# A change to a kernel

A Trainium2 kernel in raw Bass for eight cores. Each change is traced through the code before it is run; then its result is given, and at the end why.

## The inputs

From the reference program:

~~~python
kernel_name = 'mk_decoder_postln_d1_seqx_r8_474e57'
~~~

The reference program's inputs, by name, type and shape, before any split over the cores:

~~~text
x: float32 [8, 128, 512]
ctx_4096: float32 [8, 128, 512]
L0_attn_Wq: float32 [512, 512]
L0_attn_Wk: float32 [512, 128]
L0_attn_Wv: float32 [512, 128]
L0_attn_Wo: float32 [512, 512]
L0_xattn_Wq: float32 [512, 4096]
L0_xattn_Wk: float32 [512, 512]
L0_xattn_Wv: float32 [512, 512]
L0_xattn_Wo: float32 [4096, 512]
L0_ffn_gate_w: float32 [8, 512]
L0_ffn_base_w: float32 [512, 512]
L0_ffn_base_b: float32 [512]
L0_ffn_lora_A: float32 [8, 16, 512]
L0_ffn_lora_B: float32 [8, 512, 16]
~~~

## The kernel

This version passes the check below. Parts that the changes do not touch are left out, as marked.

~~~python
import itertools
from contextlib import ExitStack
import numpy as np
import concourse.bass as bass
from concourse import mybir
F32 = mybir.dt.float32
F32R = mybir.dt.float32r
BF16 = mybir.dt.bfloat16
U32 = mybir.dt.uint32
ALU = mybir.AluOpType
ACT = mybir.ActivationFunctionType
AX_X = mybir.AxisListType.X
NCORES = 8
P = 128
B, T, D = 8, 128, 512
C = D // P
H, KV, HD = 32, 8, 16
GS = H // KV
HALF = HD // 2
KD = KV * HD
NS = KV
QUAD = 2 * HD
XH, XG, XD = 32, 4, 128
HB = 4
QBLOCKS = XH // HB
BLOCK_G = XH // XG // HB
NU = XH // 2
XSCALE = float(XD) ** -0.5
KEYS = 2 * T
E, R, TOPK = 8, 16, 2
ER = E * R
SCALING = 2.0
EPS = 1e-5
MASKED = -1e30
BIAS_ROWS = 3
C_COS, C_SIN, C_NSIN, C_IOTA = 0, HD, HD + HALF, HD + 2 * HALF
C_N = C_IOTA + E
XK, XV = 0, 1
def q_block(b):
    return 2 + b if b < 3 else 2 * b
def o_block(b):
    return 5 + 2 * b if b < QBLOCKS - 2 else 2 + QBLOCKS + b
BASE = 2 + 2 * QBLOCKS
LORA = BASE + 1
NW = LORA + 1
AG = ER + E
RAWS, SPLITS = 4, 6
EARLY = 4
OUT_SLOTS = 4
OUT_HALVES = [0] + [2] * 6 + [1] * 5 + [3] * 3 + [2]
def decoder(nc, x, xt_in, context, sa_wq, sa_wkv, sa_wo, stream, lora, base_b, table, out):
    with ExitStack() as ctx:
        def sbuf(name, shape, dt=F32, scope=ctx):
            return scope.enter_context(nc.sbuf_tensor(name, shape, dt))
        def sem(name):
            return ctx.enter_context(nc.semaphore(name))
        bank = [ctx.enter_context(nc.psum_tensor(f"bank{i}", [P, 512], F32)) for i in range(8)]
        ident = sbuf("ident", [P, P])
        identb = sbuf("identb", [P, P], BF16)
        maskb = sbuf("maskb", [P, P], BF16)
        consts = sbuf("consts", [P, C_N])
        ones = sbuf("ones", [1, P])
        x1 = sbuf("x1", [P, D])
        y = sbuf("y", [P, D])
        xth = sbuf("xth", [P, C, T], F32R)
        xtl = sbuf("xtl", [P, C, T], F32R)
        stats = sbuf("stats", [P, 2, 6])
        meanvar = sbuf("meanvar", [P, 3, 2])
        rms = sbuf("rms", [P, 3, 3])
        squares = sbuf("squares", [P, 3])
        shift = sbuf("shift", [P, 1])
        eps = sbuf("eps", [P, 1])
        unread = sbuf("unread", [P, 6])
        raw = [sbuf(f"raw{i}", [P, C, D]) for i in range(RAWS)]
        wh = [sbuf(f"wh{i}", [P, C, D], F32R) for i in range(EARLY)]
        wl = [sbuf(f"wl{i}", [P, C, D], F32R) for i in range(EARLY)]
        cx_raw = sbuf("cx_raw", [P, C, T])
        cxh = sbuf("cxh", [P, C, T], F32R)
        cxl = sbuf("cxl", [P, C, T], F32R)
        kraw = sbuf("kraw", [P, D])
        kh = sbuf("kh", [P, XG, KEYS], F32R)
        kl = sbuf("kl", [P, XG, KEYS], F32R)
        vh = sbuf("vh", [P, 2, XG, XD], F32R)
        vl = sbuf("vl", [P, 2, XG, XD], F32R)
        sa = ExitStack()
        wkv = sbuf("wkv", [P, C, 2 * KD], F32, sa)
        wo = sbuf("wo", [P, C, D], F32, sa)
        xt = sbuf("xt", [P, C, T], F32, sa)
        rot2 = sbuf("rot2", [P, 4, H // 2, HD], F32, sa)
        qrot = sbuf("qrot", [P, 2, D // 2], F32, sa)
        kpad = sbuf("kpad", [P, 2, 2, NS // 2, 2, HD], F32, sa)
        qt = sbuf("qt", [P, C, T], F32, sa)
# ... lines 93 to 109 left out
        xp = sbuf("xp", [P, 2, 2, KEYS], F32, xa)
        xpth = sbuf("xpth", [P, 2, 2, 2 * T], F32R, xa)
        xptl = sbuf("xptl", [P, 2, 2, 2 * T], F32R, xa)
        xoh = sbuf("xoh", [P, OUT_SLOTS, 2 * T], F32R, xa)
        xol = sbuf("xol", [P, OUT_SLOTS, 2 * T], F32R, xa)
        xmax = sbuf("xmax", [P, 2, 2], F32, xa)
        xsum = sbuf("xsum", [P, 2, 2, 2], F32, xa)
# ... lines 117 to 136 left out
        wq_in = [sem(f"wq_in{part}") for part in range(4)]
        raw_in = [sem(f"raw_in{s}") for s in range(RAWS)]
        first_keys_in, first_values_in = sem("first_keys_in"), sem("first_values_in")
        bias_in, stored = sem("bias_in"), sem("stored")
        w_hi, w_hi_pool, w_split = sem("w_hi"), sem("w_hi_pool"), sem("w_split")
        xt_landed, k_ready, v_ready, q_ready = (sem(n) for n in ("xt_landed", "k_ready", "v_ready", "q_ready"))
        roped_k, roped_q, v_copied = sem("roped_k"), sem("roped_q"), sem("v_copied")
        kt_ready, kt_copied, qt_ready, qt_copied = (sem(n) for n in ("kt_ready", "kt_copied", "qt_ready", "qt_copied"))
        s_ready, max_set, exp_done = (sem(n) for n in ("s_ready", "max_set", "exp_done"))
        pt_ready, pt_copied, pt_copied_dve = (sem(n) for n in ("pt_ready", "pt_copied", "pt_copied_dve"))
        sum_ready, at_ready = sem("sum_ready"), sem("at_ready")
        at_copied, proj_ready = sem("at_copied"), sem("proj_ready")
        cx_hi, cx_split = sem("cx_hi"), sem("cx_split")
        x1_ready, x1t_ready, x1_hi, x1_split = (sem(n) for n in ("x1_ready", "x1t_ready", "x1_hi", "x1_split"))
        k_done, k_copied, kx_ready, k_hi, k_split = (sem(n) for n in ("k_done", "k_copied", "kx_ready", "k_hi", "k_split"))
        v_done, v_hi, v_split = sem("v_done"), sem("v_hi"), sem("v_split")
        xq_done, xq_copied, xqt_ready, xq_hi, xq_split = (
            sem(n) for n in ("xq_done", "xq_copied", "xqt_ready", "xq_hi", "xq_split"))
        xs_done, xmax_set, xexp_done, xp_normed = (sem(n) for n in ("xs_done", "xmax_set", "xexp_done", "xp_normed"))
        xpt_ready, xpt_hi, xpt_split = sem("xpt_ready"), sem("xpt_hi"), sem("xpt_split")
        xo_ready, xo_hi, xo_split, xout_done = (sem(n) for n in ("xo_ready", "xo_hi", "xo_split", "xout_done"))
        x2_ready, x2t_ready = sem("x2_ready"), sem("x2t_ready")
        x2t_copied = [sem(f"x2t_copied{a}") for a in range(2)]
        base_skip, bias_set = sem("base_skip"), sem("bias_set")
        std_set, std_ready, std_copied, spread_set = (sem(n) for n in ("std_set", "std_ready", "std_copied", "spread_set"))
        ag_ready, top_set, top_exp, wlow_set = (sem(n) for n in ("ag_ready", "top_set", "top_exp", "wlow_set"))
        lw_ready, lw_copied, ff_ready, out_set = (sem(n) for n in ("lw_ready", "lw_copied", "ff_ready", "out_set"))
        var_ready, sd_ready, ff_done, left_set = (sem(n) for n in ("var_ready", "sd_ready", "ff_done", "left_set"))
        dve_chain = sem("dve_chain")
        block = ctx.enter_context(nc.Block())
        QB, KEYB, VALB, QTB, KTB = bank[0:2], bank[6], bank[0], (bank[5], bank[1]), (bank[0], bank[6])
        SC, WO_ACC = bank[2:6], bank[7]
        KB, VB, KXB, X1B = (bank[4], bank[0]), bank[1], bank[2], (bank[3], bank[5])
        XS, XPT, XO, XQT, XQ, XY = bank[0:2], bank[2:4], bank[4], bank[5], bank[6], bank[7]
        WARM_START, WARM_NORM = 6, 6
        X2B, FFB, AGB, LWB, IDLE = bank[0:2], bank[2:4], bank[4], bank[5], bank[6]
        def PT(w):
            return bank[6] if w % 2 == 0 else bank[0]
        def SUM(c):
            return (bank[1] if c < C - 1 else bank[3])[:, 0:T]
        def AT(c):
            return bank[1][:, T:2 * T] if c < 2 else bank[2][:, 0:T] if c == 2 else bank[5][:, 0:T]
        DVE_WAVES = (1, 3, 5)
        ACT_WAVES = [w for w in range(NS) if w not in DVE_WAVES]
        def PT_COPIED(w):
            if w in DVE_WAVES:
                return pt_copied_dve, DVE_WAVES.index(w) + 1
            return pt_copied, ACT_WAVES.index(w) + 1
        def chunked(ap):
            return ap[:, :].rearrange("p (c n) -> p c n", c=C)
        def flat(ap):
            return ap.rearrange("p a b -> p (a b)")
        def raw_count(n):
            return 16 * (n // RAWS + 1)
        HALVES = [slice(a * (D // 2), (a + 1) * (D // 2)) for a in range(2)]
        def piece(tile, n, j):
            return tile[n % len(tile)][:, j, :]
        def base_rows(c):
            return raw[BASE % RAWS][:, c, :]
        def lora_rows():
            return flat(raw[LORA % RAWS][:])[:, 0:D]
        def gate_rows(c):
            return flat(raw[LORA % RAWS][:])[:, D + c * AG:D + (c + 1) * AG]
        PIECES = [(n, j) for n in range(BASE) for j in range(C)]
        POOL_PIECES = [(n, j) for n in (XK, XV) for j in range(C)]
        ACT_PIECES = [piece for piece in PIECES if piece not in POOL_PIECES]
        def piece_no(n, j):
            return n * C + j + 1
        def HIGH_SET(n, j):
            if (n, j) in POOL_PIECES:
                return w_hi_pool, POOL_PIECES.index((n, j)) + 1
            return w_hi, ACT_PIECES.index((n, j)) + 1
        @block.sync
        def _(sp):
            def query_weights(a, half):
                chunks = slice(half * C // 2, (half + 1) * C // 2)
                sp.dma_start(wq[:, a, chunks, :], sa_wq[a, :, chunks, :]).then_inc(wq_in[2 * a + half], 16)
            sp.dma_start(xt[:], xt_in).then_inc(xt_landed, 16)
            query_weights(0, 0)
            sp.dma_start(consts[:], table).then_inc(consts_in, 16)
            query_weights(0, 1)
            sp.dma_start(wkv[:, :, 0:KD], sa_wkv[:, :, 0:KD]).then_inc(wk_in, 16)
            sp.wait_ge(wq_in[0], 16)
            query_weights(1, 0)
            sp.wait_ge(wq_in[1], 16)
# ... lines 222 to 225 left out
            for n in range(NW):
# ... lines 227 to 233 left out
                elif n == XV:
                    sp.dma_start(wo[:], sa_wo).then_inc(wo_in, 16)
                    sp.dma_start(raw[n][:, 0:C // 2, :], stream[n][:, 0:C // 2, :]).then_inc(first_values_in, 16)
                    sp.dma_start(raw[n][:, C // 2:, :], stream[n][:, C // 2:, :]).then_inc(raw_in[n], 16)
                else:
                    sp.dma_start(raw[n % RAWS][:], stream[n]).then_inc(raw_in[n % RAWS], 16)
                if n == BASE:
# ... lines 241 to 247 left out
        def _(pool):
# ... lines 249 to 268 left out
            for n, j in PIECES:
                if (n, j) in POOL_PIECES:
                    if j < C // 2:
                        pool.wait_ge(first_keys_in if n == XK else first_values_in, 16)
                    else:
                        pool.wait_ge(raw_in[n], 16)
                    pool.tensor_copy(piece(wh, n, j), piece(raw, n, j)).then_inc(w_hi_pool, 1)
# ... lines 276 to 295 left out
        def _(pe):
            def transpose_blocks(dst, srcs):
                for j, s in enumerate(srcs):
                    last = pe.transpose(dst[:, j * P:(j + 1) * P], s, ident[:])
                return last
            def passes(lh, ll, rh, rl):
                return [(ll, rh), (lh, rl), (lh, rh)]
            def run(o, ops, first=True, last=True):
                for i, (l, r) in enumerate(ops):
                    mm = pe.matmul(o, l, r, start=(first and i == 0), stop=(last and i == len(ops) - 1),
                                   skip_group_check=True)
                return mm
            def times_block(sh, sl, n, chunks=range(C)):
                ops = []
                for c in chunks:
                    ops += passes(sh[:, c, :], sl[:, c, :], wh[n % SPLITS][:, c, :], wl[n % SPLITS][:, c, :])
                return ops
            def warm_up(n, unread_bank=bank[4]):
                column, row = (nc.const_aps.tensor(1.0, [P, width], BF16) for width in (1, 512))
                for _ in range(n):
                    pe.matmul(unread_bank[0:1, :], column, row, start=True, stop=True)
            def project_q(a, chunks):
                if a == 0 and chunks[0] == 0:
                    pe.wait_ge(xt_landed, 16)
                for c in chunks:
                    if c % (C // 2) == 0:
                        pe.wait_ge(wq_in[2 * a + c // (C // 2)], 16)
                    mm = pe.matmul(QB[a][:, 0:D // 2], xt[:, c, :], wq[:, a, c, :],
                                   start=(c == 0), stop=(c == C - 1), skip_group_check=True)
                    if c == C - 1:
                        mm.then_inc(q_ready, 1)
            def project_k():
                pe.wait_ge(wk_in, 16)
                for c in range(C):
                    mm = pe.matmul(KEYB[:, 0:KD], xt[:, c, :], wkv[:, c, 0:KD], start=(c == 0), stop=(c == C - 1),
                                   skip_group_check=True)
                mm.then_inc(k_ready, 1)
            def project_v():
                pe.wait_ge(wv_in, 16)
                pe.wait_ge(kt_copied, 1)
                for c in range(C):
                    mm = pe.matmul(VALB[:, 0:KD], xt[:, c, :], wkv[:, c, KD:2 * KD], start=(c == 0), stop=(c == C - 1),
                                   skip_group_check=True)
                mm.then_inc(v_ready, 1)
            def add_x(chunks):
                for c in chunks:
                    pe.matmul(WO_ACC[:, c * P:(c + 1) * P], xt[:, c, :], ident[:], start=(c == 0), stop=False,
                              skip_group_check=True)
            def transpose_k(half):
                pe.wait_ge(roped_k, half + 1)
                transpose_blocks(KTB[half], [kpad[:, half, e].rearrange("p r e d -> p (r e d)") for e in range(2)])\
                    .then_inc(kt_ready, 1)
            def transpose_q(half):
                pe.wait_ge(roped_q, half + 1)
                transpose_blocks(QTB[half], [qrot[:, half, j * P:(j + 1) * P] for j in range(2)]).then_inc(qt_ready, 1)
            def masked(waves):
                for w in waves:
                    if w >= NS // 2:
                        pe.wait_ge(exp_done, w - NS // 2 + 1)
                    elif w == NS // 2 - 1:
                        pe.wait_ge(qt_copied, 1)
                    pe.matmul(SC[w % (NS // 2)][:], identb[:], maskb[:].unsqueeze(1).to_broadcast([P, GS, T]),
                              start=True, stop=False, skip_group_check=True)
            def scores(half, slots):
                pe.wait_ge(kt_copied, half + 1)
                pe.wait_ge(qt_copied, half + 1)
                for j in range(2):
                    for r in slots:
                        rows = slice(r * QUAD, (r + 1) * QUAD)
                        mm = pe.matmul(SC[r][:, 2 * j * T:2 * (j + 1) * T], qt[rows, 2 * half + j, :], kt[rows, half, :],
                                       start=False, stop=(j == 1), skip_group_check=True)
                        if j == 1:
                            mm.then_inc(s_ready, 1)
            def transpose_probs(w):
                pe.wait_ge(exp_done, w + 1)
                if w == 0:
                    pe.wait_ge(kt_copied, 2)
                elif w == 1:
                    pe.wait_ge(v_copied, 1)
                elif w >= 2:
                    pe.wait_ge(*PT_COPIED(w - 2))
                transpose_blocks(PT(w), [probs[:, w % 2, j, :] for j in range(GS)]).then_inc(pt_ready, 1)
            def by_quadrant(o, c, stationary):
                for e in range(2):
                    for quad in range(4):
                        w, i = 2 * c + quad // 2, 2 * (quad % 2) + e
                        mm = pe.matmul(o[quad * QUAD:(quad + 1) * QUAD, 0:T], stationary(w, (1 - e) * HD),
                                       pt[:, w % 4, i, :], start=(e == 0), stop=(e == 1), skip_group_check=True)
                return mm
            def weigh_values(c):
# ... lines 386 to 398 left out
            def project_out(c):
                pe.wait_ge(at_copied, c + 1)
                if c == 0:
                    pe.wait_ge(wo_in, 16)
                mm = pe.matmul(WO_ACC[:], attn_t[:, c, :], wo[:, c, :], start=False, stop=(c == C - 1),
                               skip_group_check=True)
                if c == C - 1:
                    mm.then_inc(proj_ready, 1)
            def project_keys(src, chunks=range(C)):
                for c in chunks:
                    if src == 0:
                        if c == 0:
                            pe.wait_ge(exp_done, NS - 1)
                        pe.wait_ge(cx_split, 1)
                        pe.wait_ge(w_split, piece_no(XK, c))
                    else:
                        pe.wait_ge(x1_split, 2)
                    mm = run(KB[src][:], times_block(*((cxh, cxl), (xth, xtl))[src], XK, (c,)), c == 0, c == C - 1)
                    if c == C - 1:
                        mm.then_inc(k_done, 1)
            def project_values(src, chunks=range(C)):
                for c in chunks:
                    if src == 0:
                        if c == 0:
                            pe.wait_ge(at_copied, C)
                        pe.wait_ge(w_split, piece_no(XV, c))
                    elif c == 0:
                        pe.wait_ge(v_split, 1)
                    mm = run(VB[:], times_block(*((cxh, cxl), (xth, xtl))[src], XV, (c,)), c == 0, c == C - 1)
                    if c == C - 1:
                        mm.then_inc(v_done, 1)
            def transpose_keys(src):
                pe.wait_ge(k_copied, src + 1)
                if src == 0:
                    pe.wait_ge(at_copied, C)
                else:
                    pe.wait_ge(k_split, 1)
                transpose_blocks(KXB, [kraw[:, g * XD:(g + 1) * XD] for g in range(XG)]).then_inc(kx_ready, 1)
            def transpose_x1():
                for a in range(2):
                    pe.wait_ge(x1_ready, a + 1)
                    transpose_blocks(X1B[a], [x1[:, c * P:(c + 1) * P] for c in (2 * a, 2 * a + 1)]).then_inc(x1t_ready, 1)
            def project_queries(b, halves=(0, 1)):
                n = q_block(b)
                for half in halves:
                    pe.wait_ge(w_split, piece_no(n, 2 * half + 1))
                    if half == 0:
                        if b == 0:
                            pe.wait_ge(x1_split, 2)
                            pe.wait_ge(at_copied, C)
                        else:
                            pe.wait_ge(xq_copied, b)
                    mm = run(XQ[:], times_block(xth, xtl, n, range(2 * half, 2 * half + 2)), half == 0, half == 1)
                    if half == 1:
                        mm.then_inc(xq_done, 1)
            def transpose_queries(b):
                pe.wait_ge(xq_copied, b + 1)
                if b >= 1:
                    pe.wait_ge(xq_split, b)
                transpose_blocks(XQT, [qraw[:, j * XD:(j + 1) * XD] for j in range(HB)]).then_inc(xqt_ready, 1)
            def cross_scores(u):
                b, g = u // 2, u // 2 // BLOCK_G
                if u % 2 == 0:
                    pe.wait_ge(xq_split, b + 1)
                if u == 0:
                    pe.wait_ge(k_split, 2)
                elif u == 1:
                    pe.wait_ge(v_split, 2)
                else:
                    pe.wait_ge(xp_normed, u - 1)
                for j in range(2):
                    h = 2 * (u % 2) + j
                    mm = run(XS[u % 2][:, j * KEYS:(j + 1) * KEYS],
                             passes(xqh[:, b % 2, h, :], xql[:, b % 2, h, :], kh[:, g, :], kl[:, g, :]))
                mm.then_inc(xs_done, 1)
            def cross_transpose(u):
                pe.wait_ge(xp_normed, u + 1)
                if u >= 2:
                    pe.wait_ge(xpt_split, u - 1)
                transpose_blocks(XPT[u % 2], [xp[:, u % 2, j, s * T:(s + 1) * T] for s in range(2) for j in range(2)])\
                    .then_inc(xpt_ready, 1)
            def cross_values(u):
                g = u // 2 // BLOCK_G
                pe.wait_ge(xpt_hi, u + 1)
                if u >= 1:
                    pe.wait_ge(xo_split, u)
                ops = []
                for s in range(2):
                    ops += [(vl[:, s, g, :], xpth[:, u % 2, s, :]), (vh[:, s, g, :], xpth[:, u % 2, s, :])]
                run(XO[:, 0:2 * T], ops, True, False)
                pe.wait_ge(xpt_split, u + 1)
                run(XO[:, 0:2 * T], [(vh[:, s, g, :], xptl[:, u % 2, s, :]) for s in range(2)], False, True)\
                    .then_inc(xo_ready, 1)
            def cross_out(u, heads=(0, 1)):
                n, slot = o_block(u // 2), u % OUT_SLOTS
                pe.wait_ge(xo_hi, u + 1)
                if u % 2 == 0:
                    pe.wait_ge(w_split, piece_no(n, C - 1))
                high, low = [], []
                for j in heads:
                    cols, h = slice(j * T, (j + 1) * T), 2 * (u % 2) + j
                    high += [(xoh[:, slot, cols], wl[n % SPLITS][:, h, :]), (xoh[:, slot, cols], wh[n % SPLITS][:, h, :])]
                    low += [(xol[:, slot, cols], wh[n % SPLITS][:, h, :])]
                run(XY[:], high, (u, heads[0]) == (0, 0), False)
                pe.wait_ge(xo_split, u + 1)
                mm = run(XY[:], low, False, (u, heads[-1]) == (NU - 1, 1))
                if heads[-1] == 1:
                    mm.then_inc(xout_done, 1)
            next_half = itertools.count()
            def cross_outs(count):
                while count:
                    u, j = divmod(next(next_half), 2)
                    if j == 0 and count >= 2:
                        next(next_half)
                        cross_out(u)
                        count -= 2
                    else:
                        cross_out(u, (j,))
                        count -= 1
            warm_up(WARM_START)
            pe.wait_ge(made, 5)
            masked(range(NS // 2 - 1))
            project_q(0, (0, 1))
            add_x((0, 1))
            project_q(0, (2, 3))
            add_x((2, 3))
            project_k()
            transpose_q(0)
            project_q(1, (0,))
            masked((NS // 2 - 1,))
            transpose_k(0)
            project_q(1, (1,))
            scores(0, range(NS // 2))
            transpose_k(1)
            project_q(1, (2, 3))
# ... lines 534 to 542 left out
            masked((6, 7))
            scores(1, (2, 3))
            transpose_probs(4)
            weigh_values(1)
            transpose_probs(5)
            project_out(0)
            transpose_probs(6)
            transpose_probs(7)
            weigh_values(2)
            weigh_values(3)
            project_out(1)
            project_out(2)
            project_out(3)
            project_keys(0)
            project_values(0, (0,))
            transpose_x1()
            project_values(0, (1, 2, 3))
            project_keys(1)
            transpose_keys(0)
            project_queries(0)
            transpose_keys(1)
            project_values(1, (0,))
            transpose_queries(0)
            project_values(1, (1, 2, 3))
            cross_scores(0)
            project_queries(1)
            cross_scores(1)
            for u in range(NU):
                b = u // 2 + 2
                if u == 0:
                    cross_transpose(0)
                if u % 2 == 0 and b - 1 < QBLOCKS:
                    transpose_queries(b - 1)
                if 1 <= u < NU - 1:
                    cross_scores(u + 1)
                if u == NU - 1:
                    cross_outs(2)
                if u >= 1:
                    cross_transpose(u)
                if b < QBLOCKS:
                    project_queries(b, (u % 2,))
                cross_outs(OUT_HALVES[u])
                cross_values(u)
                if u == NU - 1:
                    pe.matmul(XY[:], ident[:], x1[:], start=False, stop=False, skip_group_check=True)
            cross_outs(2)
            pe.wait_ge(xpt_split, NU)
            pe.wait_ge(raw_in[LORA % RAWS], raw_count(LORA))
            pe.wait_ge(base_skip, C)
            warm_up(WARM_NORM, IDLE)
            for a in range(2):
                pe.wait_ge(x2_ready, a + 1)
                transpose_blocks(X2B[a], [x1[:, c * P:(c + 1) * P] for c in (2 * a, 2 * a + 1)]).then_inc(x2t_ready, 1)
            for c in range(C):
                if c % 2 == 0:
                    pe.wait_ge(x2t_copied[c // 2], 1)
                mm = pe.matmul(AGB[:, 0:AG], x2t[:, c, :], gate_rows(c), start=(c == 0), stop=(c == C - 1))
            mm.then_inc(ag_ready, 1)
            for c in range(C):
                if c == C - 1:
                    pe.wait_ge(wlow_set, 1)
                    pe.transpose(LWB[:, 0:T], wlow[:], ident[:]).then_inc(lw_ready, 1)
                for a in range(2):
                    pe.matmul(FFB[a][:, 0:D // 2], x2t[:, c, :], base_rows(c)[:, HALVES[a]], start=(c == 0), stop=False,
                              skip_group_check=True)
            pe.wait_ge(std_set, 1)
            pe.transpose(IDLE[0:BIAS_ROWS, 0:T], std_cols[:].bitcast(F32), ident[:]).then_inc(std_ready, 1)
            pe.wait_ge(lw_copied, 1)
            for a in range(2):
                pe.matmul(FFB[a][:, 0:D // 2], lw[:], lora_rows()[:, HALVES[a]], start=False, stop=False,
                          skip_group_check=True)
            pe.wait_ge(std_copied, 1)
            pe.wait_ge(bias_set, 6)
            for a in range(2):
                pe.matmul(FFB[a][:, 0:D // 2], std_rows[:], bias_rows[:, HALVES[a]], start=False, stop=True,
                          skip_group_check=True).then_inc(ff_ready, 1)
        @block.scalar
        def _(act):
            pieces = iter(ACT_PIECES)
            def copy(o, i, scale=1.0):
                return act.activation(o, i, ACT.Copy, scale=scale)
            def weights_high(count):
                for _ in range(count):
                    n, j = next(pieces, (None, None))
                    if n is None:
                        return
                    if j == 0:
                        act.wait_ge(raw_in[n % RAWS], raw_count(n))
                        if n == EARLY:
                            act.wait_ge(proj_ready, 1)
                        if n >= SPLITS:
                            act.wait_ge(*LAST_USE(n - SPLITS))
                    copy(piece(wh, n, j), piece(raw, n, j)).then_inc(w_hi, 1)
            def LAST_USE(n):
                if n == XK:
                    return k_done, 2
                if n == XV:
                    return v_done, 2
                for b in range(QBLOCKS):
                    if n == q_block(b):
                        return xq_done, b + 1
                    if n == o_block(b):
                        return xout_done, 2 * b + 2
            def exponentials(g):
                act.wait_ge(max_set, g + 1)
                if g >= 2:
                    act.wait_ge(pt_ready, g - 1)
                for i in range(GS):
                    last = act.activation(probs[:, g % 2, i, :], SC[g % len(SC)][:, i * T:(i + 1) * T], ACT.Exp,
                                          bias=smax[:, g % len(SC), i:i + 1])
                last.then_inc(exp_done, 1)
            def keys_in_blocks():
                for half in range(2):
                    act.wait_ge(kt_ready, half + 1)
                    copy(kt[:, half, :], KTB[half][:, 0:2 * T]).then_inc(kt_copied, 1)
            def queries_scaled(half):
                act.wait_ge(qt_ready, half + 1)
                copy(qt[:, 2 * half:2 * half + 2, :], QTB[half][:, 0:2 * T].rearrange("p (c n) -> p c n", c=2), HD ** -0.5)\
                    .then_inc(qt_copied, 1)
            def probs_copy(g):
                act.wait_ge(pt_ready, g + 1)
                if g >= 4:
                    act.wait_ge(at_ready, g // 2 - 1)
                copy(pt[:, g % 4], chunked(PT(g))).then_inc(pt_copied, 1)
            def keys_copy(src):
                act.wait_ge(k_done, src + 1)
                if src == 1:
                    act.wait_ge(kx_ready, 1)
                copy(kraw[:], KB[src][:]).then_inc(k_copied, 1)
            def keys_high(src):
                act.wait_ge(kx_ready, src + 1)
                copy(kh[:, :, src * T:(src + 1) * T], chunked(KXB)).then_inc(k_hi, 1)
            def values_high(src):
                act.wait_ge(v_done, src + 1)
                copy(vh[:, src], chunked(VB)).then_inc(v_hi, 1)
            def queries_copy(b):
                act.wait_ge(xq_done, b + 1)
                if b >= 1:
                    act.wait_ge(xqt_ready, b)
                copy(qraw[:], XQ[:], XSCALE).then_inc(xq_copied, 1)
            def queries_high(b):
                act.wait_ge(xqt_ready, b + 1)
                if b >= 2:
                    act.wait_ge(xs_done, 2 * (b - 1))
                copy(xqh[:, b % 2], chunked(XQT)).then_inc(xq_hi, 1)
            def cross_exp(u):
                act.wait_ge(xmax_set, u + 1)
                for j in range(2):
                    s = XS[u % 2][:, j * KEYS:(j + 1) * KEYS]
                    last = act.activation(s, s, ACT.Exp, bias=xmax[:, u % 2, j:j + 1],
                                          accum_out=xsum[:, u % 2, 0, j:j + 1])
                last.then_inc(xexp_done, 1)
            def cross_pt_high(u):
                act.wait_ge(xpt_ready, u + 1)
                if u >= 2:
                    act.wait_ge(xo_ready, u - 1)
                copy(xpth[:, u % 2], XPT[u % 2][:, :].rearrange("p (s n) -> p s n", s=2)).then_inc(xpt_hi, 1)
            brought = iter(range(6))
            def bring_table(function):
                i = next(brought)
                act.activation(unread[:, i:i + 1], eps[:], function)
            def deviation(k):
                act.wait_ge(var_ready, k + 1)
                act.activation(rms[:, k, 0:1], meanvar[:, k, 1:2], ACT.Sqrt, bias=eps[:] if k < 2 else spread[:, 2:3])\
                    .then_inc(sd_ready, 1)
            def rows_high(banks, ready, done):
                for a in range(2):
                    act.wait_ge(ready, a + 1)
                    copy(xth[:, 2 * a:2 * a + 2, :], banks[a][:, 0:2 * T].rearrange("p (c n) -> p c n", c=2)).then_inc(done, 1)
            act.wait_ge(made, 13)
            bring_table(ACT.Exp)
            queries_scaled(0)
            keys_in_blocks()
            exponentials(0)
            exponentials(1)
            probs_copy(0)
            exponentials(2)
            exponentials(3)
            probs_copy(2)
            exponentials(4)
            exponentials(5)
            probs_copy(4)
            exponentials(6)
            exponentials(7)
            probs_copy(6)
            probs_copy(7)
            bring_table(ACT.Sqrt)
            weights_high(4)
            deviation(0)
            weights_high(2)
            keys_copy(0)
            rows_high(X1B, x1t_ready, x1_hi)
            weights_high(2)
            values_high(0)
            bring_table(ACT.Exp)
            weights_high(2)
            keys_high(0)
            keys_copy(1)
# ... lines 741 to 750 left out
            weights_high(1)
            for u in range(NU):
                b = u // 2 + 2
                if u == 0:
# ... lines 755 to 757 left out
                if u >= 1:
                    cross_pt_high(u)
                if u + 1 < NU:
                    cross_exp(u + 1)
                if u % 2 == 1 and b < QBLOCKS:
# ... lines 763 to 785 left out
        def _(dve):
            chain = [0]
            def link(ins):
                chain[0] += 1
                ins.then_inc(dve_chain, 1)
                dve.wait_ge(dve_chain, chain[0])
            def low(o, whole, high):
                return dve.tensor_tensor(o, whole, high.bitcast(F32), ALU.subtract)
            def rotate(src, heads, part, beside):
                v, r1 = (t.rearrange("p (h d) -> p h d", h=heads) for t in (src, beside))
                r2 = rot2[:, part, 0:heads, :]
                cos = consts[:, C_COS:C_COS + HD].unsqueeze(1).to_broadcast([P, heads, HD])
                nsin = consts[:, C_NSIN:C_NSIN + HALF].unsqueeze(1).to_broadcast([P, heads, HALF])
                sin = consts[:, C_SIN:C_SIN + HALF].unsqueeze(1).to_broadcast([P, heads, HALF])
                dve.tensor_tensor(r1, v, cos, ALU.mult)
                dve.tensor_tensor(r2[:, :, 0:HALF], v[:, :, HALF:], nsin, ALU.mult)
                link(dve.tensor_tensor(r2[:, :, HALF:], v[:, :, 0:HALF], sin, ALU.mult))
                return r1, r2
            def rope_k(half):
                r1, r2 = rotate(KEYB[:, half * KD // 2:(half + 1) * KD // 2], KV // 2, 2 + half, KEYB[:, 2 * KD + half * KD // 2:2 * KD + (half + 1) * KD // 2])
                for e in range(2):
                    last = dve.tensor_tensor(kpad[:, half, e, :, e, :], r1, r2, ALU.add)
                last.then_inc(roped_k, 1)
            def rope_q(half):
                dve.wait_ge(q_ready, half + 1)
                r1, r2 = (r.rearrange("p (r j e) d -> p r j (e d)", r=NS // 2, j=2)
                          for r in rotate(QB[half][:, 0:D // 2], H // 2, half, QB[half][:, D // 2:D]))
                dve.tensor_tensor(qrot[:, half].rearrange("p (j r n) -> p r j n", j=2, r=NS // 2), r1, r2, ALU.add)\
                    .then_inc(roped_q, 1)
            def values_in_blocks():
                dve.wait_ge(v_ready, 1)
                dve.tensor_copy(vpad[:, :, HD:2 * HD], VALB[:, 0:KD].rearrange("p (g d) -> p g d", g=KV))\
                    .then_inc(v_copied, 1)
            def queries_scaled(half):
                dve.wait_ge(qt_ready, half + 1)
                dve.tensor_scalar(qt[:, 2 * half:2 * half + 2, :], QTB[half][:, 0:2 * T].rearrange("p (c n) -> p c n", c=2),
                                  HD ** -0.5, None, ALU.mult).then_inc(qt_copied, 1)
            def probs_copy(g):
                dve.wait_ge(pt_ready, g + 1)
                if g >= 4:
                    dve.wait_ge(at_ready, g // 2 - 1)
                dve.tensor_copy(pt[:, g % 4], chunked(PT(g))).then_inc(pt_copied_dve, 1)
            def negated_maximum(g):
                dve.wait_ge(s_ready, g + 1)
                if g >= len(SC):
                    dve.wait_ge(exp_done, g - len(SC) + 1)
                dve.tensor_reduce(smax[:, g % len(SC), :], chunked(SC[g % len(SC)]), AX_X, ALU.max, negate=True)\
                    .then_inc(max_set, 1)
            def attn_normalized(c):
                dve.wait_ge(sum_ready, c + 1)
                if c < 2:
                    dve.wait_ge(at_ready, c + 1)
                link(dve.reciprocal(share_of[:, c % 2, :], SUM(c)))
                dve.wait_ge(at_ready, c + 1)
                dve.tensor_tensor(attn_t[:, c, :], AT(c), share_of[:, c % 2, :], ALU.mult).then_inc(at_copied, 1)
            def moments(k, sources, ready=None):
                for a, src in enumerate(sources):
                    if ready:
                        dve.wait_ge(ready, a + 1)
                    last = dve.bn_stats(stats[:, a, :], src)
                link(last)
                dve.bn_aggr(meanvar[:, k, :], stats[:, 0:len(sources), :]).then_inc(var_ready, 1)
                dve.wait_ge(var_ready, k + 1)
            def inverse_deviation(k, added=EPS, total=None):
                root, r, inverse = rms[:, k, 0:1], rms[:, k, 1:2], rms[:, k, 2:3]
                total = inverse if total is None else total
                link(dve.tensor_scalar(total, meanvar[:, k, 1:2], added, None, ALU.add))
                link(dve.reciprocal(inverse, total))
                dve.wait_ge(sd_ready, k + 1)
                dve.tensor_scalar(r, root, inverse, -0.5, ALU.mult, ALU.mult)
                link(dve.tensor_scalar(squares[:, k:k + 1], root, inverse, root, ALU.mult, ALU.mult))
                link(dve.tensor_scalar(r, squares[:, k:k + 1], -3.0, r, ALU.add, ALU.mult))
            def normalized(k, o, src):
                return dve.tensor_scalar(o, src, meanvar[:, k, 0:1], rms[:, k, 1:2], ALU.subtract, ALU.mult)
            def layer_norm(k, src, done):
                moments(k, (src[:],))
                inverse_deviation(k)
                for a in range(2):
                    normalized(k, x1[:, HALVES[a]], src[:, HALVES[a]]).then_inc(done, 1)
            def centre(k, src, done):
                moments(k, (src[:],))
                for a in range(2):
                    dve.tensor_scalar(x1[:, HALVES[a]], src[:, HALVES[a]], meanvar[:, k, 0:1], None, ALU.subtract)\
                        .then_inc(done, 1)
            def deviation_columns(k):
                total, std, scaled_eps = (spread[:, i:i + 1] for i in range(3))
                dve.tensor_scalar(scaled_eps, total, EPS, None, ALU.mult).then_inc(spread_set, 1)
                link(dve.tensor_scalar(std, total, rms[:, k, 1:2], None, ALU.mult))
                link(dve.tensor_copy(std_cols[:, 0:2], std.to_broadcast([P, 2])))
                dve.tensor_scalar(std_cols[:, 2:3], std, std_cols[:, 0:1].bitcast(F32), None, ALU.subtract).then_inc(std_set, 1)
            def rows_low(banks, high, done):
                for a in range(2):
                    dve.wait_ge(high, a + 1)
                    s = slice(2 * a, 2 * a + 2)
                    low(xtl[:, s, :], banks[a][:, 0:2 * T].rearrange("p (c n) -> p c n", c=2), xth[:, s, :]).then_inc(done, 1)
            def keys_low(src):
                dve.wait_ge(k_hi, src + 1)
                s = slice(src * T, (src + 1) * T)
                low(kl[:, :, s], chunked(KXB), kh[:, :, s]).then_inc(k_split, 1)
            def values_low(src):
                dve.wait_ge(v_hi, src + 1)
                low(vl[:, src], chunked(VB), vh[:, src]).then_inc(v_split, 1)
            def queries_low(b):
                dve.wait_ge(xq_hi, b + 1)
                low(xql[:, b % 2], chunked(XQT), xqh[:, b % 2]).then_inc(xq_split, 1)
            def cross_max(u):
                dve.wait_ge(xs_done, u + 1)
                if u >= 2:
                    dve.wait_ge(xexp_done, u - 1)
                dve.tensor_reduce(xmax[:, u % 2, :], XS[u % 2][:, :].rearrange("p (j k) -> p j k", j=2), AX_X, ALU.max,
                                  negate=True).then_inc(xmax_set, 1)
            def cross_norm(u):
                dve.wait_ge(xexp_done, u + 1)
                if u >= 2:
                    dve.wait_ge(xpt_ready, u - 1)
                link(dve.reciprocal(xsum[:, u % 2, 1, :], xsum[:, u % 2, 0, :]))
                for j in range(2):
                    last = dve.tensor_scalar(xp[:, u % 2, j, :], XS[u % 2][:, j * KEYS:(j + 1) * KEYS],
                                             xsum[:, u % 2, 1, j:j + 1], None, ALU.mult)
                last.then_inc(xp_normed, 1)
            def cross_pt_low(u):
                dve.wait_ge(xpt_hi, u + 1)
                low(xptl[:, u % 2], XPT[u % 2][:, :].rearrange("p (s n) -> p s n", s=2), xpth[:, u % 2]).then_inc(xpt_split, 1)
            def split_out(u):
                dve.wait_ge(xo_ready, u + 1)
                if u >= OUT_SLOTS:
                    dve.wait_ge(xout_done, u - OUT_SLOTS + 1)
                dve.tensor_copy(xoh[:, u % OUT_SLOTS], XO[:, 0:2 * T]).then_inc(xo_hi, 1)
                dve.wait_ge(xo_hi, u + 1)
                low(xol[:, u % OUT_SLOTS], XO[:, 0:2 * T], xoh[:, u % OUT_SLOTS]).then_inc(xo_split, 1)
            dve.wait_ge(made, 6)
            dve.wait_ge(consts_in, 16)
            rope_q(0)
            dve.wait_ge(k_ready, 1)
            rope_k(0)
            rope_k(1)
            negated_maximum(0)
            negated_maximum(1)
            rope_q(1)
            values_in_blocks()
            negated_maximum(2)
            queries_scaled(1)
            negated_maximum(3)
            probs_copy(1)
            negated_maximum(4)
            negated_maximum(5)
            attn_normalized(0)
            probs_copy(3)
            negated_maximum(6)
            negated_maximum(7)
            attn_normalized(1)
            probs_copy(5)
            attn_normalized(2)
            attn_normalized(3)
            dve.wait_ge(proj_ready, 1)
            layer_norm(0, WO_ACC, x1_ready)
            rows_low(X1B, x1_hi, x1_split)
            values_low(0)
            keys_low(0)
            keys_low(1)
            queries_low(0)
            cross_max(0)
            values_low(1)
            cross_norm(0)
            cross_max(1)
            cross_pt_low(0)
            queries_low(1)
            cross_norm(1)
            for u in range(1, NU):
                split_out(u - 1)
                if u + 1 < NU:
                    cross_max(u + 1)
                if u % 2 == 0 and u // 2 + 1 < QBLOCKS:
                    queries_low(u // 2 + 1)
                cross_pt_low(u)
                if u + 1 < NU:
                    cross_norm(u + 1)
            split_out(NU - 1)
            dve.wait_ge(xout_done, NU)
            centre(1, XY, x2_ready)
            dve.wait_ge(x2t_ready, 2)
            dve.tensor_copy(x2t[:, 2:4, :], X2B[1][:, 0:2 * T].rearrange("p (c n) -> p c n", c=2)).then_inc(x2t_copied[1], 1)
            inverse_deviation(1, total=spread[:, 0:1])
            dve.wait_ge(ag_ready, 1)
            link(dve.max(top[:], AGB[:, ER:AG]))
            dve.tensor_tensor(share[:, 0:1], top[:, 1:2], top[:, 0:1], ALU.subtract).then_inc(top_set, 1)
            link(dve.max_index(topi[:], top[:], AGB[:, ER:AG]))
            link(dve.tensor_copy(topf[:], topi[:, 0:TOPK]))
            for i in range(TOPK):
                last = dve.tensor_scalar(gates[:, i], consts[:, C_IOTA:C_IOTA + E], topf[:, i:i + 1], None, ALU.is_equal)
            link(last)
            dve.wait_ge(top_exp, 1)
            dve.tensor_scalar(share[:, 2:3], share[:, 1:2], 1.0, 1.0 / SCALING, ALU.add, ALU.mult)
            link(dve.scalar_tensor_tensor(gates[:, 2], gates[:, 1], share[:, 1:2], gates[:, 0], ALU.mult, ALU.add))
            link(dve.reciprocal(share[:, 3:4], share[:, 2:3]))
            dve.scalar_tensor_tensor(wlow[:].rearrange("p (e r) -> p e r", e=E),
                                     AGB[:, 0:ER].rearrange("p (e r) -> p e r", e=E), share[:, 3:4],
                                     gates[:, 2].unsqueeze(2).to_broadcast([P, E, R]), ALU.mult, ALU.mult)\
                .then_inc(wlow_set, 1)
            deviation_columns(1)
            moments(2, [b[:, 0:D // 2] for b in FFB], ff_ready)
            inverse_deviation(2, added=spread[:, 2:3])
            dve.scalar_tensor_tensor(shift[:], meanvar[:, 2, 0:1], -1.0, rms[:, 2, 1:2], ALU.mult, ALU.mult)\
                .then_inc(ff_done, 1)
            normalized(2, y[:, HALVES[0]], FFB[0][:, 0:D // 2]).then_inc(left_set, 1)
def _rows_by_chunk(w):
    return np.ascontiguousarray(w.reshape(-1, P, w.shape[1]).transpose(1, 0, 2))
def _stream(wq, wk, wv, wo, base_w):
    blocks = {XK: _rows_by_chunk(wk), XV: _rows_by_chunk(wv), BASE: _rows_by_chunk(base_w.T)}
    for b in range(QBLOCKS):
        blocks[q_block(b)] = _rows_by_chunk(wq[:, b * HB * XD:(b + 1) * HB * XD])
        blocks[o_block(b)] = _rows_by_chunk(wo[b * HB * XD:(b + 1) * HB * XD, :])
    return np.stack([blocks[n] for n in range(LORA)])
def _table():
    inv = (1.0 / np.float32(500000.0) ** (np.arange(0, HD, 2, dtype=np.float32) / np.float32(HD))).astype(np.float32)
    angle = np.arange(T, dtype=np.float32)[:, None] * inv[None, :]
    cos, sin = np.cos(angle), np.sin(angle)
    iota = np.broadcast_to(np.arange(E, dtype=np.float32), (T, E))
    return np.ascontiguousarray(np.concatenate([cos, cos, sin, -sin, iota], axis=1).astype(np.float32))
def kernel(x, ctx_4096, L0_attn_Wq, L0_attn_Wk, L0_attn_Wv, L0_attn_Wo, L0_xattn_Wq, L0_xattn_Wk, L0_xattn_Wv,
# ... lines 1006 to 1022 left out
    maps = [{"x": np.ascontiguousarray(x[b]), "xt": _rows_by_chunk(x[b].T), "context": _rows_by_chunk(context[b].T),
             **shared} for b in range(NCORES)]
    nc = bacc.Bacc("TRN2", target_bir_lowering=False, num_devices=NCORES)
    args = [nc.dram_tensor(f"in_{n}", maps[0][n].shape, F32, kind="ExternalInput").ap()
            for n in ("x", "xt", "context", "wq", "wkv", "wo", "stream", "lora", "base_b", "table")]
    o = nc.dram_tensor("out", (T, D), F32, kind="ExternalOutput").ap()
# ... lines 1029 to 1032 left out
~~~

## The check

Each version is built for the chip and then run in the instruction-level simulator with its race detector on. The run must end, and the outputs must be finite and agree with the reference within bounds. A version can fail by a data race, a semaphore race, a deadlock, NaN or inf, wrong values, a read of memory that it has not written, or a refusal by the build. The simulator fills memory that was never written with NaN and refuses most reads of bytes that still belong to an earlier tile.

## Change 1, to the kernel above

~~~diff
--- before.py
+++ after.py
@@ -47,7 +47,8 @@
 RAWS, SPLITS = 4, 6
 EARLY = 4
 OUT_SLOTS = 4
-OUT_HALVES = [0] + [2] * 6 + [1] * 5 + [3] * 3 + [2]
+OUT_HALVES = [0] * 2 + [2] * 6 + [1, 1, 2, 1] + [3] * 3 + [2]
+PAIRED = NU - 2
 def decoder(nc, x, xt_in, context, sa_wq, sa_wkv, sa_wo, stream, lora, base_b, table, out):
     with ExitStack() as ctx:
         def sbuf(name, shape, dt=F32, scope=ctx):
@@ -176,6 +177,12 @@
             return (bank[1] if c < C - 1 else bank[3])[:, 0:T]
         def AT(c):
             return bank[1][:, T:2 * T] if c < 2 else bank[2][:, 0:T] if c == 2 else bank[5][:, 0:T]
+        def XO_READY(u):
+            return xo_ready, u // 2 + 1 if u < PAIRED else PAIRED // 2 + u - PAIRED + 1
+        def XO_HALF(u):
+            if u >= PAIRED:
+                return (XQ, XQT)[u % 2][:, 0:2 * T]
+            return XO[:, (u % 2) * 2 * T:(u % 2 + 1) * 2 * T]
         DVE_WAVES = (1, 3, 5)
         ACT_WAVES = [w for w in range(NS) if w not in DVE_WAVES]
         def PT_COPIED(w):
@@ -479,16 +486,16 @@
                     .then_inc(xpt_ready, 1)
             def cross_values(u):
                 g = u // 2 // BLOCK_G
+                units, o = (slice(0, 2), XO[:]) if u < PAIRED else (slice(u % 2, u % 2 + 1), XO_HALF(u))
                 pe.wait_ge(xpt_hi, u + 1)
-                if u >= 1:
-                    pe.wait_ge(xo_split, u)
+                if 2 <= u < PAIRED:
+                    pe.wait_ge(xo_split, u - 1)
                 ops = []
                 for s in range(2):
-                    ops += [(vl[:, s, g, :], xpth[:, u % 2, s, :]), (vh[:, s, g, :], xpth[:, u % 2, s, :])]
-                run(XO[:, 0:2 * T], ops, True, False)
+                    ops += [(vl[:, s, g, :], xpth[:, units, s, :]), (vh[:, s, g, :], xpth[:, units, s, :])]
+                run(o, ops, True, False)
                 pe.wait_ge(xpt_split, u + 1)
-                run(XO[:, 0:2 * T], [(vh[:, s, g, :], xptl[:, u % 2, s, :]) for s in range(2)], False, True)\
-                    .then_inc(xo_ready, 1)
+                run(o, [(vh[:, s, g, :], xptl[:, units, s, :]) for s in range(2)], False, True).then_inc(xo_ready, 1)
             def cross_out(u, heads=(0, 1)):
                 n, slot = o_block(u // 2), u % OUT_SLOTS
                 pe.wait_ge(xo_hi, u + 1)
@@ -582,7 +589,8 @@
                 if b < QBLOCKS:
                     project_queries(b, (u % 2,))
                 cross_outs(OUT_HALVES[u])
-                cross_values(u)
+                if u % 2 == 1 or u >= PAIRED:
+                    cross_values(u)
                 if u == NU - 1:
                     pe.matmul(XY[:], ident[:], x1[:], start=False, stop=False, skip_group_check=True)
             cross_outs(2)
@@ -695,7 +703,7 @@
             def cross_pt_high(u):
                 act.wait_ge(xpt_ready, u + 1)
                 if u >= 2:
-                    act.wait_ge(xo_ready, u - 1)
+                    act.wait_ge(*XO_READY(u - 2))
                 copy(xpth[:, u % 2], XPT[u % 2][:, :].rearrange("p (s n) -> p s n", s=2)).then_inc(xpt_hi, 1)
             brought = iter(range(6))
             def bring_table(function):
@@ -907,12 +915,12 @@
                 dve.wait_ge(xpt_hi, u + 1)
                 low(xptl[:, u % 2], XPT[u % 2][:, :].rearrange("p (s n) -> p s n", s=2), xpth[:, u % 2]).then_inc(xpt_split, 1)
             def split_out(u):
-                dve.wait_ge(xo_ready, u + 1)
+                dve.wait_ge(*XO_READY(u))
                 if u >= OUT_SLOTS:
                     dve.wait_ge(xout_done, u - OUT_SLOTS + 1)
-                dve.tensor_copy(xoh[:, u % OUT_SLOTS], XO[:, 0:2 * T]).then_inc(xo_hi, 1)
+                dve.tensor_copy(xoh[:, u % OUT_SLOTS], XO_HALF(u)).then_inc(xo_hi, 1)
                 dve.wait_ge(xo_hi, u + 1)
-                low(xol[:, u % OUT_SLOTS], XO[:, 0:2 * T], xoh[:, u % OUT_SLOTS]).then_inc(xo_split, 1)
+                low(xol[:, u % OUT_SLOTS], XO_HALF(u), xoh[:, u % OUT_SLOTS]).then_inc(xo_split, 1)
             dve.wait_ge(made, 6)
             dve.wait_ge(consts_in, 16)
             rope_q(0)
@@ -952,7 +960,8 @@
             queries_low(1)
             cross_norm(1)
             for u in range(1, NU):
-                split_out(u - 1)
+                if u >= 2:
+                    split_out(u - 2 if u <= PAIRED else u - 1)
                 if u + 1 < NU:
                     cross_max(u + 1)
                 if u % 2 == 0 and u // 2 + 1 < QBLOCKS:
@@ -960,6 +969,8 @@
                 cross_pt_low(u)
                 if u + 1 < NU:
                     cross_norm(u + 1)
+                if u == PAIRED:
+                    split_out(PAIRED - 1)
             split_out(NU - 1)
             dve.wait_ge(xout_done, NU)
             centre(1, XY, x2_ready)
~~~

### Trace

1. Hunks in order.
 - `OUT_HALVES` is rewritten; `PAIRED = NU - 2` is new.
 - `XO_READY(u)` and `XO_HALF(u)` are new: counts on `xo_ready`; halves of bank 4, or banks 6 and 5.
 - `cross_values` takes both slots of `xpth`/`xptl` into 512 columns of `XO` when `u < PAIRED`; its `xo_split` wait changes.
 - The PE loop calls it at odd u and from 14 on.
 - `cross_pt_high` and `split_out` take their waits from `XO_READY`; `split_out` reads `XO_HALF`.
 - The DVE loop moves `split_out` one trip later, with an extra call at `u == PAIRED`.

2. Constants. NU = 16 and PAIRED = 14. `OUT_HALVES` has 2+6+4+3+1 = 16 entries, sum 0+12+5+9+2 = 28. With `cross_outs(2)` early in u = 15 and another after the loop, the total is 32 halves, exactly 16 units of two heads. Running totals after u: 1→0, 2→2, 3→4, 4→6, 5→8, 6→10, 7→12, 8→13, 9→14, 10→16, 11→17, 12→20, 13→23, 14→26, 15→30, tail→32.

3. Operand legality. `xpth` is [P,2,2,256], so `xpth[:, 0:2, s, :]` is [P,2,256], 512 moving columns into `XO[:]` [P,512]. That is one full 2 KiB bank; the Trainium skill's PSUM page allows 512 fp32 per matmul. `masked` already pairs a 3-D moving operand with a flat 512-column output, and F32R at 512 columns appears in `project_keys`. For 14 and 15 the slice is [P,1,256] into 256 columns. Both units of a pair (2k, 2k+1) have the same `g = u // 2 // BLOCK_G`, so one stationary serves both. `XO_HALF` gives columns 0:256 for even units and 256:512 for odd ones, matching slot order. Nothing illegal here.

4. Counts on `xo_ready`. Increments come at u = 1,3,5,7,9,11,13,14,15, reaching 1..9. `XO_READY(0)` = `XO_READY(1)` = 1, (6) = 4, (13) = 7, (14) = 7+0+1 = 8, (15) = 9. Each names the group that holds the unit, and PE alone increments.

5. Can `XO` be overwritten while DVE still reads it? At u = 3 PE executes `pe.wait_ge(xo_split, u - 1)`, that is 2, which needs both `split_out(0)` and `split_out(1)`. At u = 13 it needs 12, units 0..11. DVE increments `xo_split` on the second read of each half, after waiting for `xo_hi`. Both reads precede the write.

6. Can slots be overwritten before the pair is read? `cross_pt_high(2)` writes slot 0 after `xo_ready >= 1`; unit 3 writes slot 1 under the same count. Unit 4 waits for 2, that is `cross_values(3)`. Units 14 and 15 wait for 7, that is `cross_values(13)`. `xptl` has no such wait of its own, but `cross_pt_low(u)` waits `xpt_hi >= u+1`, which ACT raises only after that wait. The first paired read at u = 1 waits `xpt_hi` 2 and `xpt_split` 2, so both slots have been written.

7. Are banks 6 and 5 free at u = 14 and 15, now that `cross_values` has no wait there? The last writer of `XQ` is `project_queries(7)` at u = 10, 11; ACT reads it in `queries_copy(7)`. PE waits `xq_copied >= 8` in `transpose_queries(7)` at u = 12. `XQT` is then read by `queries_high(7)` and `queries_low(7)`; the latter waits `xq_hi >= 8`, and PE waits `xq_split >= 8` in `cross_scores(14)` at u = 13. Both banks are drained. Their first matmul has `start=True`, which clears only its own bank's bits.

8. The first later users of these banks: `warm_up(WARM_NORM, IDLE)` writes bank 6, `AGB` is bank 4, `LWB` is bank 5. Could they meet `split_out(14)` or `split_out(15)`? The tail `cross_outs(2)` is unit 15; it waits `xo_hi >= 16` and `xo_split >= 16`, so every DVE read of the three banks has completed before PE goes on.

9. DVE coverage. Trips 2..14 split units 0..12, the end of trip 14 splits 13, trip 15 splits 14, then 15. In-order, each unit once, so `xo_hi` and `xo_split` counts still mean units. Slot reuse waits `xout_done >= u-3`; `split_out(4)` in trip 6 needs 1, given at PE u = 2.

10. Does the later splitting close a cycle?
 - First trips: DVE trip 1 runs `cross_max(2)`, `cross_pt_low(1)`, `cross_norm(2)`, needing PE u = 1 scores and transpose. PE u = 1 ends in `cross_values(1)`, needing `cross_pt_low(1)`. Trip 2 `split_out(0)` then finds `xo_ready` 1, and PE u = 2 `cross_out(0)` follows. PE u = 3 needs `split_out(1)`, first in trip 3, for both `cross_out(1)` and `xo_split` 2.
 - Middle: PE u = 8 takes half of unit 6; `split_out(6)` opens trip 8 on `xo_ready` 4, from u = 7. PE u = 10 takes unit 7, split in trip 9. PE u = 13 reaches unit 11, split in trip 13 on count 6, from u = 11; its `xout_done >= 8` is met by 16 halves at u = 10.
 - End: PE u = 14 finishes unit 12, whose split opens trip 14 on count 7 from u = 13. `cross_pt_low(14)` and `cross_norm(15)` come before `split_out(13)`, so `cross_values(14)` and `cross_transpose(15)` are served. PE u = 15 begins with unit 13, split by the end of trip 14. It transposes, takes unit 14 (split on count 8 from u = 14), then runs `cross_values(15)`, fed by trip 15's `cross_pt_low(15)`. `split_out(15)` needs `xout_done` 12, 24 halves, reached in u = 14.
 No wait points forward.

11. ACT and weights. `LAST_USE` puts blocks 11, 13, 15 and 17 behind `xout_done` 2, 4, 6, 8, now reached at PE u = 3, 5, 7, 10 (before: 2, 4, 6, 10). Could ACT stop on one too early? Block 11 begins at ACT piece 36. The query blocks PE needs force only block 6 by u = 2, 8 by u = 4, 10 by u = 6. PE at u = 3 needs nothing from ACT beyond `cross_exp(3)` of ACT trip 2 and earlier pieces before `cross_out(1)`. A block needs to be taken markedly ahead of demand to block. The exact per-trip `weights_high` calls are left out; the margin seen is several trips, though not provable for every line. Other left-out Pool, Sync and ACT lines could also hold a wait on the old `xo_ready` counts; no printed line does.

12. Weighing. No race, miscount or illegal operand was found. The riskiest new access is unit 14 and 15's output in banks 6 and 5 without a wait of its own; `pe.wait_ge(xq_split, b + 1)` in `cross_scores(14)` and `pe.wait_ge(xq_copied, b + 1)` in `transpose_queries(7)` close it. The remaining risk is a deadlock through unseen ACT weight placement. The forecast is that this version passes.

Verdict before the run: it passes the check (chance of passing: 89 in 100).

### Result

The version passed the check.

## Why change 1 passed

A near version failed with a data race:

~~~text
PsumBankConflict: PSUM bank conflict (core 0): DVE READ(bank4) and the earlier PE WRITE(bank4) both use PSUM bank 4, partitions 0-31, and nothing orders them: the earlier instruction is PE instruction #628 and engine DVE is only synchronized with PE instructions through #613.
Prior Instruction I-1179 :  PE Matmult out=[dt.float32@bank4_set:[[512, 128], [1, 256]]] in=[dt.float32r@xptl_set+256:[[1024, 128], [1, 256]], dt.float32r@vh_set+896:[[1024, 128], [1, 128]]] start_tensor_calc=False stop_tensor_calc=True tile_size=(128, 128) tile_position=(0, 0)  update:S[xo_ready]++1
[cut]
~~~

From that version to this one:

~~~diff
--- before.py
+++ after.py
@@ -181,4 +181,6 @@
             return xo_ready, u // 2 + 1 if u < PAIRED else PAIRED // 2 + u - PAIRED + 1
         def XO_HALF(u):
+            if u >= PAIRED:
+                return (XQ, XQT)[u % 2][:, 0:2 * T]
             return XO[:, (u % 2) * 2 * T:(u % 2 + 1) * 2 * T]
         DVE_WAVES = (1, 3, 5)
@@ -487,5 +489,5 @@
                 units, o = (slice(0, 2), XO[:]) if u < PAIRED else (slice(u % 2, u % 2 + 1), XO_HALF(u))
                 pe.wait_ge(xpt_hi, u + 1)
-                if u >= 2:
+                if 2 <= u < PAIRED:
                     pe.wait_ge(xo_split, u - 1)
                 ops = []
~~~

The riskiest place is the output of units 14 and 15, whose `cross_values` no longer waits on `xo_split`. `if u >= PAIRED: return (XQ, XQT)[u % 2][:, 0:2 * T]` keeps it right by moving them to banks 6 and 5. Bank 6 is drained through `pe.wait_ge(xq_copied, b + 1)` in `transpose_queries(7)`, and bank 5 through `pe.wait_ge(xq_split, b + 1)` in `cross_scores(14)`.

The near version lacks that return, so unit 14 goes to columns 0:256 of bank 4. Its wait at u = 14 is `xo_split` 13, which covers units 0 to 12. `split_out(13)` needs `xo_ready` 7, already raised by `cross_values(13)`, and reads columns 256:512 of the same bank. The named matmul fits unit 14: a 256-column output, `xptl_set+256` (slot 0, s = 1) and `vh_set+896` (s = 1, g = 3). The message does not name the DVE instruction; by elimination it is `split_out(13)`, since the `xo_split` 13 wait puts `split_out(12)` before the write and `split_out(14)` waits for that matmul's own increment.

The message reports a conflict per bank although the columns are disjoint. The Trainium skill's PSUM page agrees: a different address in one bank and quadrant still collides. The original kernel was protected by `pe.wait_ge(xo_split, u)` in every `cross_values` after the first.

The trace in hindsight. The forecast was right. Step 7 decided it: units 14 and 15 land in banks whose readers PE has already waited for. It checks the destination banks but does not spell out why bank 4 would be unsafe there, namely that `split_out(13)` may still be reading it; steps 5 and 9 hold the needed counts. Steps 6, 8 and 10 close slot reuse, the later users of the three banks, and the order between PE and DVE.

Step 11 omits `queries_high(2)`, which `cross_scores(4)` at PE u = 3 waits for through `xq_split`.

Step 11 rested on the left-out per-trip `weights_high` calls and judged a margin of "several trips". The pass in the simulator settles that doubt, along with the one about old `xo_ready` counts in unseen lines; a chip run was not run.

To carry over. When two producers' outputs are packed into halves of one PSUM bank on the same partitions, check that the next write to either half is ordered against the readers of both halves (it waits for them, or they wait for it), or goes to a bank already drained: disjoint columns do not separate two engines.
